# A change to a kernel

A Trainium2 kernel in raw Bass. Each change is traced through the code before it is run; then its result is given, and at the end why.

## The inputs

The reference program's inputs, by name, type and shape:

~~~text
L0_attn_a_x: float32 [8, 512, 256]
L0_attn_a_Wq: float32 [256, 256]
L0_attn_a_Wk: float32 [256, 256]
L0_attn_a_Wv: float32 [256, 256]
L0_attn_a_Wo: float32 [256, 256]
L0_attn_a_Wbeta: float32 [16, 256]
L0_attn_a_rms_weight: float32 [256]
L0_attn_b_wq: float32 [256, 256]
L0_attn_b_bq: float32 [256]
L0_attn_b_wk: float32 [256, 256]
L0_attn_b_bk: float32 [256]
L0_attn_b_wv: float32 [256, 256]
L0_attn_b_bv: float32 [256]
L0_attn_b_wo: float32 [256, 256]
L0_attn_b_bo: float32 [256]
L0_ffn_W_exp: float32 [256, 1024]
L0_ffn_b_exp: float32 [1024]
L0_ffn_up_weights: float32 [10, 512, 2, 2]
L0_ffn_up_bias: float32 [1024]
L0_ffn_down_weights: float32 [10, 512, 2, 2]
L0_ffn_W_con: float32 [1024, 256]
L0_ffn_b_con: float32 [256]
L0_ffn_down_bias: float32 [256]
L1_attn_a_log_dt: float32 [256]
L1_attn_a_log_A_real: float32 [256, 32]
L1_attn_a_A_imag: float32 [256, 32]
L1_attn_a_C_real: float32 [256, 32]
L1_attn_a_C_imag: float32 [256, 32]
L1_attn_a_W: float32 [256, 256]
L1_attn_a_b: float32 [256]
L1_attn_b_W_in: float32 [256, 1288]
L1_attn_b_conv_w: float32 [768, 4]
L1_attn_b_conv_b: float32 [768]
L1_attn_b_dt_bias: float32 [8]
L1_attn_b_A_log: float32 [8]
L1_attn_b_norm_w: float32 [512]
L1_attn_b_W_out: float32 [512, 256]
L1_ffn_weight: float32 [256, 256]
L1_ffn_gate_w: float32 [8, 256]
L1_ffn_lora_U: float32 [8, 16, 256]
L1_ffn_lora_V: float32 [8, 256, 16]
~~~

## The kernel

This version passes the check below. Parts that the changes do not touch are left out, as marked.

~~~python
from contextlib import ExitStack
import concourse.bass as bass
from concourse import mybir
ALU = mybir.AluOpType
ACT = mybir.ActivationFunctionType
F32 = mybir.dt.float32
F32R = mybir.dt.float32r
AX = mybir.AxisListType
P = 128
B, S, D = 8, 512, 256
TPB = S // P
NT = B * TPB
KD = D // P
# ... lines 14 to 16 left out
class Core:
# ... lines 18 to 27 left out
        self.ones = sb("ones", [P, P])
# ... lines 29 to 37 left out
    def halves(self, name, shape, ctx=None):
        return (ctx or self.ctx).enter_context(self.nc.sbuf_tensor(name, shape, F32R))
    def psum(self, name, shape, ctx=None):
        return (ctx or self.ctx).enter_context(self.nc.psum_tensor(name, shape, F32))
    def sem(self, name, ctx=None):
        handle = self.nc.alloc_semaphore(name)
        self.sems.append(handle)
        return handle
# ... lines 46 to 50 left out
def spread(ap, shape, axis):
    return ap.unsqueeze(axis).broadcast_to(shape)
class RowScales:
    def __init__(self, core, tag, ctx):
        self.core = core
# ... lines 56 to 59 left out
        core = self.core
# ... lines 61 to 63 left out
        core = self.core
# ... lines 65 to 74 left out
def row_scales(nc, core, tag, aggregated=False, load=None):
# ... lines 76 to 88 left out
class Butterfly:
# ... lines 90 to 124 left out
    def run(self, nc, pool):
# ... lines 126 to 135 left out
        for n in range(2 * NSTAGE):
            up = n < NSTAGE
            rows = [self.up[:, 0, :], self.up[:, 1, :], self.up_b[:, 0, :]] if up else [
# ... lines 139 to 141 left out
            for r, row in enumerate(rows):
# ... lines 143 to 151 left out
                for o in range(2):
                    t0 = self.t[:, 2 * o, :].rearrange("p (n s) -> p n s", s=s)
                    t1 = self.t[:, 2 * o + 1, :].rearrange("p (n s) -> p n s", s=s)
                    e.tensor_tensor(v[:, :, o, :], t0, t1, ALU.add).then_inc(self.step, 1)
# ... lines 156 to 201 left out
class FeedForward:
# ... lines 203 to 205 left out
    def __init__(self, nc, core, bf, tag, tile, h_lo, psT, psH, psY, back=()):
        self.nc, self.core, self.bf, self.back = nc, core, bf, back
# ... lines 208 to 214 left out
        self.x_hi = tile("x_hi", [P, KD, S], F32R)
        self.x_lo = tile("x_lo", [P, KD, S], F32R)
# ... lines 217 to 219 left out
        sem = lambda n: core.sem(f"{tag}_{n}")
# ... lines 221 to 228 left out
    def tensor(self, pe, between):
# ... lines 230 to 242 left out
        def expand(b, m):
# ... lines 244 to 246 left out
            for k in range(KD):
                first, end = k == 0, k == KD - 1
# ... lines 249 to 252 left out
        def contract(b, j):
# ... lines 254 to 257 left out
            rows = slice(j * P, (j + 1) * P)
# ... lines 259 to 279 left out
    def scalar(self, act, between):
        nc, core, psT, psH, NH = self.nc, self.core, self.psT, self.psH, self.NH
# ... lines 282 to 287 left out
        def take_turned(b):
            for k in range(KD):
# ... lines 290 to 292 left out
                nc.scalar.activation(self.x_hi[:, k, :], psT[k], ACT.Identity).then_inc(self.x_hi_done, 1)
# ... lines 294 to 313 left out
    def vector(self, dve, between, after_rows=lambda b, j: None):
        nc, core, bf, psT, psY, NH = self.nc, self.core, self.bf, self.psT, self.psY, self.NH
        tt = nc.vector.tensor_tensor
        def split_up(k):
            nc.vector.tensor_copy(self.up_hi[:, k, :], bf.up[:, k, :]).then_inc(self.up_hi_done, 1)
            dve.wait_ge(self.up_hi_done, k + 1)
            tt(self.up_lo[:, k, :], bf.up[:, k, :], self.up_hi[:, k, :], ALU.subtract).then_inc(self.up_done, 1)
        def split_down(n):
# ... lines 322 to 324 left out
            tt(self.down[:, half, 1, :], bf.down[:, half, :], self.down[:, half, 0, :],
               ALU.subtract).then_inc(self.down_done, 1)
        def rest_of_turned(b):
            for k in range(KD):
                dve.wait_ge(self.x_hi_done, KD * b + k + 1)
                tt(self.x_lo[:, k, :], psT[k], self.x_hi[:, k, :], ALU.subtract).then_inc(self.x_lo_done, 1)
        def parts_of_hidden(b, m):
# ... lines 332 to 336 left out
            tt(self.h_lo[:, m, :], self.h[:, n % self.RING, :], self.h_hi[:, m, :],
               ALU.subtract).then_inc(self.h_lo_done, 1)
        def add_rows(b, j):
            t = TPB * b + j
            dve.wait_ge(self.xn_done, t + 1)
            tt(core.X[:, t, :], core.X[:, t, :], bf.bias_y[:], ALU.add).then_inc(self.xb_done, 1)
            dve.wait_ge(self.y_ps, t + 1)
            dve.wait_ge(self.xb_done, t + 1)
            tt(core.X[:, t, :], psY[j % 2][:, 0:D], core.X[:, t, :], ALU.add).then_inc(self.x_done, 1)
# ... lines 346 to 408 left out
def mixture_stage(nc, core, mx, tag, beside=None, out=None):
    with ExitStack() as ctx:
        ER = E_LORA * R_LORA
        G = E_LORA
# ... lines 413 to 420 left out
        psG = core.psum(f"{tag}_psG", [P, 2, 512], ctx)
        psB = core.psum(f"{tag}_psB", [P, 2, 2, 2, D], ctx)
        sem = lambda n: core.sem(f"{tag}_{n}", ctx)
# ... lines 424 to 475 left out
        def _(pe):
# ... lines 477 to 497 left out
            def base(b):
                if b >= 2:
                    pe.wait_ge(x_done, 2 * (b - 1))
                for j in range(TPB):
                    for k in range(KD):
                        last = nc.tensor.matmul(psB[:, b % 2, j // 2, j % 2, :], xnT[:, b % 2, k, j * P:(j + 1) * P],
                                                mx.base[:, k, :], start=(k == 0 and j % 2 == 0), stop=False,
                                                skip_group_check=True)
# ... lines 506 to 532 left out
        def _(dve):
            def add_rows(b, h):
# ... lines 535 to 537 left out
                nc.vector.tensor_tensor(core.X[:, t:t + 2, :], psB[:, b % 2, h], core.X[:, t:t + 2, :],
                                        ALU.add).then_inc(x_done, 1)
# ... lines 540 to 549 left out
            for b in range(B):
# ... lines 551 to 555 left out
                nc.vector.tensor_tensor(gate[:], pair[:, :, :, ER:], spread(gmax[:], [P, 2, 2, G], 3),
                                        ALU.subtract).then_inc(shifted, 1)
# ... lines 558 to 560 left out
                nc.vector.tensor_reduce(gsum[:], gate4, AX.X, ALU.add).then_inc(sum_done, 1)
# ... lines 562 to 569 left out
                for h in range(2):
                    nc.vector.tensor_tensor(
                        tg[:, 2 * h:2 * h + 2, :].rearrange("p t (e r) -> p t e r", e=G),
                        pair[:, h, :, 0:ER].rearrange("p t (e r) -> p t e r", e=G),
                        spread(gate[:, h], [P, 2, G, R_LORA], 3), ALU.mult).then_inc(tg_done, 1)
# ... lines 575 to 589 left out
NFT = HB // P
# ... lines 591 to 610 left out
class ConvTaps:
    DT, AR, DR, DI, MAG, SIN, COS, TURN, RN, FR, ABS, T0, T1, NRE, NIM, DEN = range(16)
# ... lines 613 to 636 left out
        self.steps = 0
# ... lines 638 to 707 left out
    def vector(self, nc, dve, b, j):
        v, par, f, idx, g_re, g_im, g_mag = self.v, self.par, self.f, self.idx, self.g_re, self.g_im, self.g_mag
        DT, AR, DR, DI, MAG, SIN, COS, TURN, RN, FR, ABS, T0, T1, NRE, NIM, DEN = (v[:, q, :] for q in range(16))
        AIM, CRE, CIM = (par[:, q, :] for q in (self.AIM, self.CRE, self.CIM))
        tt, ts, stt = nc.vector.tensor_tensor, nc.vector.tensor_scalar, nc.vector.scalar_tensor_tensor
# ... lines 713 to 719 left out
        def step(ins):
            self.steps += 1
            ins.then_inc(self.vec, 1)
            dve.wait_ge(self.vec, self.steps)
# ... lines 724 to 730 left out
        at = (b, j)
# ... lines 732 to 841 left out
def conv_stage(nc, core, lc, tag):
    with ExitStack() as ctx:
# ... lines 844 to 851 left out
        psO = core.psum(f"{tag}_psO", [P, 2, 2, D], ctx)
        sem = lambda n: core.sem(f"{tag}_{n}", ctx)
        xn_done, f_ps, prod_done, part_done, y_done, c_ps, g_done, o_ps, xb_done, x_done, bn_done = (
            sem("xn_done"), sem("f_ps"), sem("prod_done"), sem("part_done"), sem("y_done"), sem("c_ps"),
            sem("g_done"), sem("o_ps"), sem("xb_done"), sem("x_done"), sem("bn_done"))
        block = ctx.enter_context(nc.Block())
        steps = [(ft, blk) for ft in range(NFT) for blk in range(2)]
        tiles = lambda i, b: [(i * 2 + b) * TPB + j for j in range(TPB)]
        @block.scalar
        def _(act):
# ... lines 862 to 871 left out
            for i in range(PAIRS):
                if i + 1 < PAIRS:
                    normalize(i + 1)
                for u in range(2 * KD):
# ... lines 876 to 879 left out
                    nc.scalar.activation(g[:, i % 2, b, k, :], psY[:, u % 2, :], ACT.Gelu).then_inc(g_done, 1)
        @block.tensor
        def _(pe):
# ... lines 883 to 893 left out
            def inverse(i, u):
# ... lines 895 to 898 left out
                pe.wait_ge(g_done, max(4 * i + u - 1, 0))
# ... lines 900 to 905 left out
            def project(i, b):
                pe.wait_ge(g_done, 4 * i + KD * (b + 1))
                pe.wait_ge(x_done, 4 * (2 * i + b))
                for j in range(TPB):
                    for k in range(KD):
                        last = nc.tensor.matmul(psO[:, j // 2, j % 2, :], g[:, i % 2, b, k, j * P:(j + 1) * P],
                                                lc.w[:, k, :], start=(k == 0), stop=(k == KD - 1))
                last.then_inc(o_ps, 1)
# ... lines 914 to 925 left out
        def _(pool):
            def add(out, a, b):
                return nc.gpsimd.tensor_tensor(out, a, b, ALU.add)
            for i in range(PAIRS):
                for s, (ft, blk) in enumerate(steps):
                    halves = lambda q: prod[:, s % 2, q].rearrange("p r c b d -> p r c (b d)")
# ... lines 932 to 934 left out
                    if blk == 0:
                        add(y[:, i % 2, 0, ft], halves(0)[:, :, 0], halves(0)[:, :, 1]).then_inc(y_done, 2)
                        add(y[:, i % 2, 1, ft], halves(1)[:, :, 0], halves(1)[:, :, 1]).then_inc(part_done, 1)
                    else:
                        add(part[:], halves(0)[:, :, 0], halves(0)[:, :, 1]).then_inc(part_done, 1)
                        pool.wait_ge(part_done, 2 * (2 * i + ft + 1))
                        add(y[:, i % 2, 1, ft], y[:, i % 2, 1, ft], part[:]).then_inc(y_done, 2)
                for b in range(2):
                    for t in tiles(i, b):
# ... lines 944 to 946 left out
                        add(core.X[:, t, :], core.X[:, t, :], lc.b[:]).then_inc(xb_done, 1)
        @block.vector
        def _(dve):
# ... lines 950 to 962 left out
            def update(i, b):
                dve.wait_ge(o_ps, 2 * i + b + 1)
                for j, t in enumerate(tiles(i, b)):
                    dve.wait_ge(xb_done, t + 1)
                    nc.vector.tensor_tensor(core.X[:, t, :], psO[:, j // 2, j % 2, :], core.X[:, t, :],
                                            ALU.add).then_inc(x_done, 1)
# ... lines 969 to 994 left out
HD = D // NH
# ... lines 996 to 1004 left out
def distance_attention_stage(nc, core, bf, tag, wq, wk, bq, bk, wv, bv, wo, bo, sel):
    with ExitStack() as ctx:
# ... lines 1007 to 1021 left out
        raw = sbf("raw", [P, S])
# ... lines 1023 to 1037 left out
        psO = core.psum(f"{tag}_psO", [P, 512], ctx)
# ... lines 1039 to 1049 left out
        sem = lambda n: core.sem(f"{tag}_{n}", ctx)
# ... lines 1051 to 1090 left out
        def at(b, per, c):
            r, k = b
            return k * per + c if r is None else r * (2 * per) + (k * per + c)
# ... lines 1094 to 1197 left out
        def _(pe):
# ... lines 1199 to 1232 left out
            def turn_rows(b, own, k):
# ... lines 1234 to 1236 left out
                for j in range(TPB):
                    rows = (xn0 if b is None else xn)[:, j, k * P:(k + 1) * P]
                    last = turn(to[:, j * P:(j + 1) * P], rows, core.ident[:])
                last.then_inc(ring_in, 1)
            def project(b, p):
                to = fill(b, ("pj", p))
                pe.wait_ge(ring_out, nth(b, ("trx", KD - 1)) + 1)
                for k in range(KD):
                    last = mm(to[:], wqk[:, p // KD, k, (p % KD) * P:(p % KD + 1) * P], xnT[:, k, :],
                              start=(k == 0), stop=(k == KD - 1))
                last.then_inc(ring_in, 1)
# ... lines 1248 to 1279 left out
            def body(b, first, last):
                own, par = ago(b, -1), b[1] % 2
                out, prep = not first, not last
                for g in range(NG_H):
# ... lines 1284 to 1341 left out
                    if prep and g == 0:
                        project(b, 1)
# ... lines 1344 to 1373 left out
                    if prep and g == 1:
                        project(b, 3)
            zero = (None, 0)
            def first_batch(b, m):
# ... lines 1378 to 1381 left out
                if (b, m) in ((5, 4), (5, 6), (6, 1), (6, 4)):
                    project(None, ((5, 4), (5, 6), (6, 1), (6, 4)).index((b, m)))
# ... lines 1384 to 1409 left out
        def _(act):
# ... lines 1411 to 1428 left out
            def body(b, first, last):
                for g in range(NG_H):
# ... lines 1431 to 1437 left out
                    if g >= 1 or not first:
# ... lines 1439 to 1457 left out
        def _(pool):
# ... lines 1459 to 1468 left out
            def finish_split(b, own, p):
                pool.wait_ge(ring_out, nth(b, ("pj", p)) + 1)
                core.behind(pool)
                nc.gpsimd.tensor_tensor((sq0 if b is None else sq)[:, p, :], raw[:], raw[:],
# ... lines 1473 to 1478 left out
                nc.gpsimd.tensor_tensor(parts[:, p % 2, 2, :], rest[:], parts[:, p % 2, 1, :],
                                        ALU.subtract).then_inc(split_done, 1)
            def body(b, first, final):
                own, prep = ago(b, -1), not final
                for g in range(NG_H):
# ... lines 1484 to 1489 left out
                    for i in range(HPT):
                        for q in range(TPB):
                            d = dist[:, g % 2, i, q, :]
                            last = nc.gpsimd.tensor_scalar(d, d, -1.0, mq[:, g % 2, i, q:q + 1], ALU.mult, ALU.add)
# ... lines 1494 to 1498 left out
                    if g == 1 and not first:
                        add_bias(ago(b, 1))
            def add_bias(b):
                for j in range(TPB):
                    t = at(b, TPB, j)
                    core.behind(pool)
                    nc.gpsimd.tensor_tensor(core.X[:, t, :], core.X[:, t, :], bo_sb[:], ALU.add).then_inc(xb_done, 1)
# ... lines 1506 to 1510 left out
        def _(dve):
            tt, copy, ts = nc.vector.tensor_tensor, nc.vector.tensor_copy, nc.vector.tensor_scalar
            def scale(first, end, n):
                r = core.rstd[:, first:end]
# ... lines 1515 to 1517 left out
                nc.vector.scalar_tensor_tensor(core.shift[:, first:end], core.mv[:, first:end, 0], -1.0, r,
# ... lines 1519 to 1532 left out
            def take_projection(b, own, p):
# ... lines 1534 to 1537 left out
                ts(raw[:], ps[:], scale, bias, ALU.mult, ALU.add).then_inc(ring_out, 1)
                dve.wait_ge(ring_out, nth(b, ("pj", p)) + 1)
                reach(dve, parts_out[p % 2], at(own, 32, 16 * (p // 2)))
                copy(parts[:, p % 2, 0, :], raw[:]).then_inc(first_done, 1)
# ... lines 1542 to 1544 left out
                tt(rest[:], raw[:], parts[:, p % 2, 0, :], ALU.subtract).then_inc(rest_done, 1)
            def first_length(b, own):
# ... lines 1547 to 1551 left out
                tt(r, ps, lens[:, 0, :], ALU.subtract).then_inc(ring_out, 1)
            def other_lengths(b, own):
# ... lines 1554 to 1557 left out
                tt(lens[:, 2, :], r, lens[:, 1, :], ALU.subtract).then_inc(len_done, 1)
            def take_v(b, own, j):
                ps = drain(b, ("v", j))
                reach(dve, pv_done, at(own, NG_H, -NG_H))
                tt(va[:, own[1] % 2, j, 0:NH * VW].rearrange("p (h c) -> p h c", c=VW)[:, :, 0:HD],
                   ps[:, 0:D].rearrange("p (h d) -> p h d", h=NH), bv_sb[:].rearrange("p (h d) -> p h d", h=NH),
                   ALU.add).then_inc(ring_out, 1)
            def take_sums(b, g):
                dve.wait_ge(pv_done, at(b, NG_H, g + 1))
                copy(oT[:, g, :], psO[:]).then_inc(oT_done, 1)
            def norm_rows(b, own, j):
# ... lines 1569 to 1574 left out
                tt(on[:, j, :].rearrange("p (h d) -> p h d", h=NH), heads_ps[:, :, 0:HD],
                   spread(rec[:], [P, NH, HD], 2), ALU.mult).then_inc(ring_out, 1)
# ... lines 1577 to 1579 left out
            def add_rows(b, own, j):
# ... lines 1581 to 1583 left out
                tt(core.X[:, t, :], ps[:, 0:D], core.X[:, t, :], ALU.add).then_inc(ring_out, 1)
# ... lines 1585 to 1591 left out
            def body(b, first, last):
                own, prior = ago(b, -1), ago(b, 1)
                out, prep = not first, not last
                for g in range(NG_H):
                    clamp(b, b, g, 2)
                    clamp(b, b, g, 3)
                    if g >= 2 or not first:
# ... lines 1599 to 1683 left out
DI = 512
HM, PM = 8, 64
NST = 128
TAPS = 4
NCT = (DI + 2 * NST) // P
KI = DI // P
class StateSpaceWeights:
    def __init__(self, core, w_in, conv_w, conv_b, dt_bias, a_log, norm_w, w_out, upto):
        sb = core.sbuf
# ... lines 1693 to 1698 stand in the diff
        self.nw = sb("sw_nw", [P, KI])
        self.dtb = sb("sw_dtb", [P, HM])
        self.neg_a = sb("sw_neg_a", [P, HM])
# ... lines 1702 to 1707 stand in the diff
        for dst, src in ((self.win[:], w_in.rearrange("(k p) n -> p k n", p=P)),
                         (self.wout[:], w_out.rearrange("(k p) n -> p k n", p=P)),
                         (self.cw[:], conv_w), (self.cb[:], conv_b), (self.nw[:], norm_w),
                         (self.dtb[:], dt_bias.unsqueeze(0).broadcast_to([P, HM])),
                         (self.neg_a[:], a_log.unsqueeze(0).broadcast_to([P, HM])), (self.tri[:], upto)):
            sp.dma_start(dst, src).then_inc(self.loaded, 16)
    def scalar(self, nc, act, b):
        k = b - 2
        if k in range(KD):
            act.wait_ge(self.loaded, 128)
            nc.scalar.activation(self.win_hi[:, k, :], self.win[:, k, :], ACT.Identity).then_inc(self.win_hi_done, 1)
    def vector(self, nc, dve, b):
        k = b - 3
        if k in range(KD):
# ... lines 1722 to 1727 stand in the diff
        sbf = lambda n, s: core.sbuf(f"{tag}_{n}", s, ctx)
        win_hi, win_lo, wout, cw, cb, nw, dtb, neg_a, tri = (
            sw.win_hi, sw.win_lo, sw.wout, sw.cw, sw.cb, sw.nw, sw.dtb, sw.neg_a, sw.tri)
        xn = sbf("xn", [P, TPB, D])
        x_hi = core.halves(f"{tag}_x_hi", [P, KD, S], ctx)
        x_lo = core.halves(f"{tag}_x_lo", [P, KD, S], ctx)
        padded = sbf("padded", [P, NCT, TAPS - 1 + S])
        xbc2 = sbf("xbc", [P, 2, NCT, S])
        z2 = sbf("z", [P, 2, TPB, DI])
        dv2 = sbf("dv", [P, 2, 11, TPB, HM])
        xdt = sbf("xdt", [P, 2, DI])
        xdec = sbf("xdec", [P, 2, DI])
        b_tok = sbf("b_tok", [P, 2, NST])
        gm = sbf("gm", [P, 2, P])
        lt = sbf("lt", [P, 2, HM, P])
        st = sbf("st", [P, DI])
        st2 = sbf("st2", [P, DI])
        yo = sbf("yo", [P, DI])
        y = sbf("y", [P, TPB, DI])
        ybn = sbf("ybn", [P, TPB, 6])
        ymv = sbf("ymv", [P, TPB, 2])
        yr = sbf("yr", [P, TPB])
        yT = sbf("yT", [P, 2, KI, P])
# ... lines 1751 to 1756 stand in the diff
        sem = lambda n: core.sem(f"{tag}_{n}", ctx)
        loaded, cleared, scaled = sw.loaded, sem("cleared"), sem("scaled")
        a_exp = sem("a_exp")
        xn_done, tr_done, x_hi_done, x_lo_done = sem("xn_done"), sem("tr_done"), sem("x_hi_done"), sem("x_lo_done")
        p_ps, p_done, tap, conv_done, silu_done = sem("p_ps"), sem("p_done"), sem("tap"), sem("conv_done"), sem("silu_done")
        dt_ps, dt_step, dt_act, cs_ps = sem("dt_ps"), sem("dt_step"), sem("dt_act"), sem("cs_ps")
        x_ps, g_ps, c_ps = sem("x_ps"), sem("g_ps"), sem("c_ps")
        xdt_done, xdec_done, g_done, l_done, lexp_done, m_done = (
            sem("xdt_done"), sem("xdec_done"), sem("g_done"), sem("l_done"), sem("lexp_done"), sem("m_done"))
        yo_ps, yd_ps, st_ps, yo_done, y_done, st_done, st_step = (
            sem("yo_ps"), sem("yd_ps"), sem("st_ps"), sem("yo_done"), sem("y_done"), sem("st_done"), sem("st_step"))
# ... lines 1768 to 1772 left out
        (XD, AB, RL, DT, A, CS, TOT, DIF, EOUT, DEC, ETOT) = range(11)
# ... lines 1774 to 1778 left out
        def _(pe):
# ... lines 1780 to 1788 left out
            def project(b, v, p):
                if p == 0:
                    pe.wait_ge(x_lo_done, b * KD + 1)
                    pe.wait_ge(x_hi_done, b * KD + KD)
                elif p >= 2:
                    pe.wait_ge(p_done, b * NP_ + (p - 1))
                out = psP[:, p % 2, :]
                if p < NCT:
                    cols = slice(DI + p * P, DI + (p + 1) * P)
                    for k in range(KD):
                        nc.tensor.matmul(out, win_hi[:, k, cols], x_hi[:, k, :], start=(k == 0), stop=False)
                        nc.tensor.matmul(out, win_lo[:, k, cols], x_hi[:, k, :], start=False, stop=False)
                    if p == 0:
                        pe.wait_ge(x_lo_done, b * KD + KD)
                    for k in range(KD):
                        last = nc.tensor.matmul(out, win_hi[:, k, cols], x_lo[:, k, :], start=False, stop=(k == KD - 1))
                else:
                    rows = slice((p - NCT) * P, (p - NCT + 1) * P)
                    for k in range(KD):
                        nc.tensor.matmul(out, x_hi[:, k, rows], win_hi[:, k, 0:DI], start=(k == 0), stop=False)
                        nc.tensor.matmul(out, x_hi[:, k, rows], win_lo[:, k, 0:DI], start=False, stop=False)
                        last = nc.tensor.matmul(out, x_lo[:, k, rows], win_hi[:, k, 0:DI], start=False, stop=(k == KD - 1))
# ... lines 1811 to 1834 stand in the diff
                for p in range(2, NCT):
                    project(0, 0, p)
                sum_dt(0, 0)
                for p in range(NCT, NP_):
                    project(0, 0, p)
            def back(b, u, more):
                at = lambda per, c: b * per + c
                xbc, dv = xbc2[:, u], dv2[:, u]
                if more:
# ... lines 1844 to 1850 stand in the diff
                        pe.wait_ge(st_done, at(TPB - 1, c - 1))
                    elif c:
                        pe.wait_ge(xdt_done, at(TPB, c))
                    elif b:
                        pe.wait_ge(yT_done, at(TPB, 0))
                    for k in range(KI):
                        last = nc.tensor.transpose(psX[:, k * P:(k + 1) * P], xbc[:, k, q], core.ident[:])
                    last.then_inc(x_ps, 1)
                    if c:
                        pe.wait_ge(g_done, at(TPB, c))
                    elif b:
                        pe.wait_ge(x_done, at(TPB, 0))
                    nc.tensor.transpose(psG[:, 0:NST], xbc[:, KI, q], core.ident[:])
                    nc.tensor.matmul(psG[:, NST:2 * NST], xbc[:, KI, q], xbc[:, KI + 1, q],
                                     start=True, stop=True).then_inc(g_ps, 1)
                    if b or c:
                        pe.wait_ge(l_done, at(TPB, c))
                    for h in range(HM):
                        last = nc.tensor.transpose(psC[:, h // 4, (h % 4) * P:(h % 4 + 1) * P],
                                                   dv[:, CS, c, h:h + 1].broadcast_to([P, P]), core.ident[:])
                    last.then_inc(c_ps, 1)
                chunk_inputs(0)
                for c in range(TPB):
                    q = slice(c * P, (c + 1) * P)
                    if more and c == 0:
                        project(b + 1, 1 - u, 0)
                        project(b + 1, 1 - u, 1)
                    if more and c == 1:
# ... lines 1879 to 1896 stand in the diff
                    for h in range(HM):
                        last = nc.tensor.matmul(psY[:, h * PM:(h + 1) * PM], lt[:, c % 2, h, :],
                                                xdt[:, c % 2, h * PM:(h + 1) * PM], start=True, stop=True)
                    last.then_inc(yd_ps, 1)
                def turn_gated(j):
                    pe.wait_ge(yz_done, at(TPB, j + 1))
                    if b or j:
                        pe.wait_ge(yT_done, at(TPB, j))
                    for k in range(KI):
# ... lines 1906 to 1914 stand in the diff
                        turn_gated(j)
                    if more:
                        project(b + 1, 1 - u, NCT + j)
                        if j == 2:
                            sum_dt(b + 1, 1 - u)
                    pe.wait_ge(yT_done, at(TPB, j + 1))
                    if b or j:
                        pe.wait_ge(x_done, at(TPB, j))
                    else:
                        pe.wait_ge(scaled, KI)
                    for k in range(KI):
                        last = nc.tensor.matmul(psG[:, 0:D], yT[:, j % 2, k, :], wout[:, k, :],
# ... lines 1927 to 1930 left out
        def _(act):
# ... lines 1932 to 1939 left out
            def take_rows(b):
                for k in range(KD):
                    act.wait_ge(tr_done, b * KD + (k + 1))
                    a(x_hi[:, k, :], psP[:, k, :], ACT.Identity).then_inc(x_hi_done, 1)
# ... lines 1944 to 1951 left out
                    a(z2[:, v, p - NCT, :], psP[:, p % 2, :], ACT.Silu).then_inc(p_done, 1)
            def silu(b, v, c):
                act.wait_ge(conv_done, b * NCT + (c + 1))
# ... lines 1955 to 1961 stand in the diff
                act.wait_ge(dt_act, b * 6 + 2)
                a(dv[:, AB], dv[:, AB], ACT.Ln, bias=core.ones[:, 0:1]).then_inc(dt_act, 1)
            def front():
# ... lines 1965 to 1977 left out
                normalise(1)
            def back(b, u, more):
                at = lambda per, c: b * per + c
# ... lines 1981 to 1987 stand in the diff
                    act.wait_ge(c_ps, at(TPB, n + 1))
                    if b or n >= 2:
                        act.wait_ge(yd_ps, at(TPB, max(n - 1, 0)))
                    for h in range(HM):
                        last = a(lt[:, n % 2, h, :], psC[:, h // 4, (h % 4) * P:(h % 4 + 1) * P], ACT.Relu,
                                 bias=dv[:, CS, n, h:h + 1], scale=-1.0)
# ... lines 1994 to 2035 left out
        def _(pool):
            tt = nc.gpsimd.tensor_tensor
            nc.gpsimd.memset(padded[:, :, 0:TAPS - 1], 0.0).then_inc(cleared, 1)
            heads = lambda tile: tile.rearrange("p (h q) -> p h q", h=HM)
            for b in range(B):
                at = lambda per, c: b * per + c
                dv = dv2[:, b % 2]
                for c in range(TPB):
                    if c == 0:
                        pool.wait_ge(dt_act, at(6, 6))
                    if c + 1 < TPB:
# ... lines 2047 to 2049 left out
                        tt(heads(xdec[:, c % 2, :]), heads(xdt[:, c % 2, :]),
                           spread(dv[:, DEC, c, :], [P, HM, PM], 2), ALU.mult).then_inc(xdec_done, 1)
                    if 0 < c < TPB - 1:
                        pool.wait_ge(st_done, at(TPB - 1, c))
                        tt(heads(st2[:]), heads(st[:]), spread(dv[:, ETOT, c, :], [P, HM, PM], 2),
                           ALU.mult).then_inc(st_step, 1)
                    pool.wait_ge(lexp_done, at(TPB, c + 1))
                    pool.wait_ge(g_done, at(TPB, c + 1))
                    tt(lt[:, c % 2], lt[:, c % 2], spread(gm[:, c % 2, :], [P, HM, P], 1), ALU.mult).then_inc(m_done, 1)
        @block.vector
        def _(dve):
            tt, ts, stt = nc.vector.tensor_tensor, nc.vector.tensor_scalar, nc.vector.scalar_tensor_tensor
            heads = lambda tile: tile.rearrange("p (h q) -> p h q", h=HM)
            dve.wait_ge(loaded, 128)
            def convolve(b, v, c):
                dve.wait_ge(p_done, b * NP_ + (c + 1))
                src, o = padded[:, c], xbc2[:, v, c, :]
                for j in range(TAPS - 1):
                    if j:
                        dve.wait_ge(tap, b * (NCT * (TAPS - 2)) + (c * (TAPS - 2) + j))
                    last = stt(o, src[:, j:j + S], cw[:, c, j:j + 1], o, ALU.mult, ALU.add)
                    last.then_inc(tap if j < TAPS - 2 else conv_done, 1)
# ... lines 2072 to 2097 stand in the diff
                    dve.wait_ge(x_hi_done, b * KD + k + 1)
                    tt(x_lo[:, k, :], psP[:, k, :], x_hi[:, k, :], ALU.subtract).then_inc(x_lo_done, 1)
            def front():
                rest_of_rows(0)
# ... lines 2102 to 2104 left out
                dt_biased(0, 0)
# ... lines 2106 to 2111 left out
            def back(b, u, more):
                at = lambda per, c: b * per + c
                dv = dv2[:, u]
                def chunk_inputs(c):
# ... lines 2116 to 2121 left out
                    tt(heads(xdt[:, c % 2, :]), heads(psX[:]), spread(dv[:, DT, c, :], [P, HM, PM], 2),
# ... lines 2123 to 2126 left out
                    nc.vector.tensor_copy(b_tok[:, c % 2, :], psG[:, 0:NST])
                    tt(gm[:, c % 2, :], psG[:, NST:2 * NST], tri[:], ALU.mult).then_inc(g_done, 1)
                def output_from_state(c):
                    dve.wait_ge(yo_ps, at(TPB - 1, c))
                    dve.wait_ge(dt_act, at(6, 6))
                    tt(heads(yo[:]), heads(psO[:]), spread(dv[:, EOUT, c, :], [P, HM, PM], 2),
                       ALU.mult).then_inc(yo_done, 1)
                def state(c):
                    dve.wait_ge(st_ps, at(TPB - 1, c + 1))
                    if c:
                        dve.wait_ge(st_step, at(TPB - 2, c))
                        tt(st[:], psX[:], st2[:], ALU.add).then_inc(st_done, 1)
                    else:
                        nc.vector.tensor_copy(st[:], psX[:]).then_inc(st_done, 1)
                def output(c):
                    dve.wait_ge(yd_ps, at(TPB, c + 1))
                    if c:
                        dve.wait_ge(yo_done, at(TPB - 1, c))
                        tt(y[:, c, :], psY[:], yo[:], ALU.add).then_inc(y_done, 1)
# ... lines 2146 to 2154 left out
                    stt(y[:, c, :], y[:, c, :], ymv[:, c, 0:1], z2[:, u, c, :], ALU.subtract, ALU.mult).then_inc(yz_done, 1)
                if more:
                    rest_of_rows(b + 1)
                chunk_inputs(0)
                chunk_inputs(1)
                for c in range(TPB):
                    if c + 1 < TPB:
                        state(c)
                    output(c)
                    if c + 2 < TPB:
                        chunk_inputs(c + 2)
                    if c + 1 < TPB:
                        output_from_state(c + 1)
                        if more:
                            convolve(b + 1, 1 - u, c)
                if more:
                    dt_biased(b + 1, 1 - u)
                dve.wait_ge(yroot_done, at(1, 1))
                nc.vector.reciprocal(yr[:], yr[:]).then_inc(yr_done, 1)
                dve.wait_ge(yr_done, at(1, 1))
                for j in range(TPB):
                    t = at(TPB, j)
                    if more and j < 3:
                        convolve(b + 1, 1 - u, 3 + j)
                    dve.wait_ge(o_ps, at(TPB, j + 1))
                    stt(core.X[:, t, :], psG[:, 0:D], yr[:, j:j + 1], core.X[:, t, :], ALU.mult, ALU.add).then_inc(x_done, 1)
# ... lines 2181 to 2191 left out
def delta_inputs(nc, core, tag, x, ident, w_qk, w_vb, feat, tok_nbk, beside, cleared):
    with ExitStack() as ctx:
# ... lines 2194 to 2209 left out
        sem = lambda n: core.sem(f"{tag}_{n}", ctx)
# ... lines 2211 to 2236 left out
        def _(sp):
# ... lines 2238 to 2246 left out
            rows = tok_nbk.rearrange("(j p) g i f -> j p i g f", p=P)
# ... lines 2248 to 2253 left out
            for n in range(NB + 1):
                o = n - 1
                if n:
                    sp.wait_ge(nbk_done, o + 1)
                    for i in range(2):
                        sp.dma_start(rows[o // 2][:, 2 * (o % 2) + i],
# ... lines 2260 to 2401 left out
        def _(pool):
            def normalise(n):
# ... lines 2404 to 2408 left out
                for q in range(4):
                    t = (4 * g + q) * TPB + j
                    nc.gpsimd.tensor_scalar(xn[:, q, :], core.X[:, t, :], core.rstd[:, t:t + 1], core.shift[:, t:t + 1],
                                            ALU.mult, ALU.add).then_inc(xn_done, 1)
            nc.gpsimd.memset(core.ones[:], 1.0).then_inc(const_done, 1)
# ... lines 2414 to 2430 left out
        def _(dve):
# ... lines 2432 to 2437 left out
            def squares(n, q):
                dve.wait_ge(sq_done, 4 * n + q + 1)
                nc.vector.tensor_reduce(ss[:, n % 2].rearrange("p (j h) -> p j h", j=4)[:, q, :],
                                        sqr[:, q % 2, :].rearrange("p (h d) -> p h d", d=HD),
                                        AX.X, ALU.add).then_inc(ss_done, 1)
# ... lines 2443 to 2466 left out
            for n in range(NB + 1):
                if n == 1:
                    scales(2)
                if n:
# ... lines 2471 to 2473 left out
                    nc.vector.tensor_scalar(ss[:, u], ss[:, u], EPS_D, None, ALU.add).then_inc(inv_step, 1)
# ... lines 2475 to 2478 left out
                    for q in range(4):
                        q3 = qk[:, u, q, :].rearrange("p (h d) -> p h d", d=HD)
                        tt(q3, q3, spread(inv[:, q, :], [P, 2 * NH, HD], 2), ALU.mult).then_inc(norm_done, 1)
# ... lines 2482 to 2513 left out
    def at(self, per, n):
        return self.n * per + n
# ... lines 2516 to 2528 left out
def delta_scan(nc, core, tag, kx, feat, tok_nbk, wo, rms_w, masks, beside):
    with ExitStack() as ctx:
        sbf = lambda n, s: core.sbuf(f"{tag}_{n}", s, ctx)
        G, Q, H = 4, 32, 2
# ... lines 2533 to 2569 left out
        psO = psDO[0][:, 256:512].rearrange("p (j g t) -> p j g t", j=G, g=G)
# ... lines 2571 to 2573 left out
        sem = lambda n: core.sem(f"{tag}_{n}", ctx)
# ... lines 2575 to 2598 left out
        def _(sp):
# ... lines 2600 to 2607 left out
            def load_kx(c):
                for h in range(2 * G):
                    rows = slice(h * HD, (h + 1) * HD)
                    sp.dma_start(flat(kx[rows, h]), k_d[c][rows].rearrange("p j n -> p (j n)")).then_inc(kx_in, 16)
# ... lines 2612 to 2664 left out
        def _(pe):
# ... lines 2666 to 2713 left out
            def turn(ch, more):
# ... lines 2715 to 2720 left out
                for g in range(G):
                    for j in range(G):
                        last = mm(psB[strip(j), :, 8 * g:8 * g + 8].rearrange("p t h -> p h t"),
                                  wg[:, G * j + g].rearrange("p x t -> p (x t)"), kx[:, :, j, ch.u, g, :], start=True, stop=True,
                                  skip_group_check=True)
# ... lines 2726 to 2735 left out
                for h in range(H):
                    for j in range(G):
                        for g in range(G):
                            last = mm(psD[h][strip(g), j].rearrange("p i t -> p (i t)"),
                                      wtm[:, G * j + g].rearrange("p e t -> p (e t)"),
                                      core.ident[:, h * 64:(h + 1) * 64], start=(j == 0), stop=False,
                                      skip_group_check=True)
# ... lines 2743 to 2861 left out
        def _(dve):
# ... lines 2863 to 2873 left out
            def solve(ch):
# ... lines 2875 to 2877 left out
                for p in range(CT // 2):
# ... lines 2879 to 2885 left out
                    else:
                        first, row, col = ((lo - 3) * 48 + (s - 2) * 8 + 7, 48, 8) if s < 8 else (
# ... lines 2888 to 2895 left out
                        red(window(al, at(lo, s), [[AL + 1, nx], [AL, nt]]),
                            window(pb, first - s, [[row + col, nx], [row, nt], [1, s + 1]]), AX.X, ALU.add).then_inc(sol, 1)
                        n += 1
                    if nx == 2:
                        step(n)
                        own_col = window(al, at(lo + 1, lo), [[AL, nt - 1], [1, 1]])
                        stt(own_col, window(bg, CT + s + (lo + 1) * Q, [[Q, nt - 1], [1, 1]]),
                            window(al, at(lo, s), [[1, 1]]), own_col, ALU.mult, ALU.add).then_inc(sol, 1)
# ... lines 2904 to 2907 left out
            def tile_add(y, u):
# ... lines 2909 to 2912 left out
                stt(core.X[:, t, :], (psY, al)[u][:, 0:D], r[:, u:u + 1], core.X[:, t, :], ALU.mult,
                    ALU.add).then_inc(x_done, 1)
# ... lines 2915 to 2923 left out
            def turn(ch, more):
# ... lines 2925 to 2931 left out
                if ch.n:
                    ch.wait(dve, x_ps, 1, 1)
                    tt(residual, vT[:, :, ch.u], psX, ALU.subtract).then_inc(wt_done, 1)
# ... lines 2935 to 2980 left out
def hybrid_layers_program(nc, x, ident, w_qk, w_vb, d_wo, rms_w, par, before, own,
# ... lines 2982 to 2986 left out
    with ExitStack() as ctx:
        core = Core(nc, ctx)
        tok_nbk = nc.dram_tensor("tok_nbk", [S, 4, 4, P], F32).ap()
# ... lines 2990 to 3015 left out
        sw = StateSpaceWeights(core, w_in, conv_w, conv_b, dt_bias, a_log, norm_w, w_out, upto)
# ... lines 3017 to 3031 left out
    par, before, own = delta_constants()
# ... lines 3033 to 3063 left out
~~~

## The check

Each version is built for the chip and then run in the instruction-level simulator with its race detector on. The run must end, and the outputs must be finite and agree with the reference within bounds. A version can fail by a data race, a semaphore race, a deadlock, NaN or inf, wrong values, a read of memory that it has not written, or a refusal by the build. The simulator fills memory that was never written with NaN and refuses most reads of bytes that still belong to an earlier tile.

## Change 1, to the kernel above

~~~diff
--- before.py
+++ after.py
@@ -1693,6 +1693,7 @@
         WIN = 2 * DI + 2 * NST + HM
         self.win = sb("sw_win", [P, KD, WIN])
         self.win_hi, self.win_lo = core.halves("sw_win_hi", [P, KD, WIN]), core.halves("sw_win_lo", [P, KD, WIN])
+        self.wdt = core.halves("sw_wdt", [P, KD, 2, HM])
         self.wout = sb("sw_wout", [P, KI, D])
         self.cw = sb("sw_cw", [P, NCT, TAPS])
         self.cb = sb("sw_cb", [P, NCT])
@@ -1702,6 +1703,7 @@
         self.tri = sb("sw_tri", [P, P])
         self.loaded = core.sem("sw_loaded")
         self.win_hi_done, self.win_done = core.sem("sw_win_hi_done"), core.sem("sw_win_done")
+        self.wdt_hi_done, self.wdt_done = core.sem("sw_wdt_hi_done"), core.sem("sw_wdt_done")
         self.sources = (w_in, conv_w, conv_b, dt_bias, a_log, norm_w, w_out, upto)
     def load(self, sp):
         w_in, conv_w, conv_b, dt_bias, a_log, norm_w, w_out, upto = self.sources
@@ -1722,6 +1724,12 @@
             dve.wait_ge(self.win_hi_done, k + 1)
             nc.vector.tensor_tensor(self.win_lo[:, k, :], self.win[:, k, :], self.win_hi[:, k, :],
                                     ALU.subtract).then_inc(self.win_done, 1)
+        if b == B - 3:
+            steps = self.win[:, :, 2 * DI + 2 * NST:]
+            nc.vector.tensor_copy(self.wdt[:, :, 0, :], steps).then_inc(self.wdt_hi_done, 1)
+            dve.wait_ge(self.wdt_hi_done, 1)
+            nc.vector.tensor_tensor(self.wdt[:, :, 1, :], steps, self.wdt[:, :, 0, :],
+                                    ALU.subtract).then_inc(self.wdt_done, 1)
 def state_space_stage(nc, core, tag, sw):
     with ExitStack() as ctx:
         WIN = 2 * DI + 2 * NST + HM
@@ -1751,6 +1759,7 @@
         psP = core.psum(f"{tag}_psP", [P, 2, 512], ctx)
         psX = core.psum(f"{tag}_psX", [P, 512], ctx)
         psG = core.psum(f"{tag}_psG", [P, 512], ctx)
+        psDT, psCS = psG[:, D:D + 2 * TPB * HM], psG[:, D + 2 * TPB * HM:D + 4 * TPB * HM]
         psC = core.psum(f"{tag}_psC", [P, 2, 512], ctx)
         psY = core.psum(f"{tag}_psY", [P, 512], ctx)
         psO = core.psum(f"{tag}_psO", [P, 512], ctx)
@@ -1811,24 +1820,27 @@
                 last.then_inc(p_ps, 1)
             def project_dt(b):
                 for j in range(TPB):
-                    rows, out = slice(j * P, (j + 1) * P), psO[:, j * HM:(j + 1) * HM]
+                    rows = slice(j * P, (j + 1) * P)
+                    both, first = psDT[:, j * 2 * HM:(j + 1) * 2 * HM], psDT[:, j * 2 * HM:j * 2 * HM + HM]
                     for k in range(KD):
-                        dt_hi, dt_lo = win_hi[:, k, WIN - HM:WIN], win_lo[:, k, WIN - HM:WIN]
-                        nc.tensor.matmul(out, x_hi[:, k, rows], dt_hi, start=(k == 0), stop=False)
-                        nc.tensor.matmul(out, x_hi[:, k, rows], dt_lo, start=False, stop=False)
-                        last = nc.tensor.matmul(out, x_lo[:, k, rows], dt_hi, start=False, stop=(k == KD - 1))
+                        nc.tensor.matmul(both, x_hi[:, k, rows], sw.wdt[:, k].rearrange("p u h -> p (u h)"),
+                                         start=(k == 0), stop=(k == KD - 1), skip_group_check=True)
+                    for k in range(KD):
+                        last = nc.tensor.matmul(first, x_lo[:, k, rows], sw.wdt[:, k, 0, :], start=False,
+                                                stop=(k == KD - 1), skip_group_check=True)
                 last.then_inc(dt_ps, 1)
             def sum_dt(b, v):
                 steps = dv2[:, v, A].rearrange("p c h -> p (c h)")
-                pe.wait_ge(dt_step, b * 7 + 4)
-                nc.tensor.matmul(psO[:, 64:64 + TPB * HM], tri[:], steps, start=True, stop=True)
-                nc.tensor.matmul(psO[:, 128:128 + TPB * HM], core.ones[:], steps,
+                pe.wait_ge(dt_step, b * 8 + 5)
+                nc.tensor.matmul(psCS[:, 0:TPB * HM], tri[:], steps, start=True, stop=True)
+                nc.tensor.matmul(psCS[:, TPB * HM:2 * TPB * HM], core.ones[:], steps,
                                  start=True, stop=True).then_inc(cs_ps, 1)
             def front():
                 for k in range(KD):
                     turn_rows(0, k)
                 pe.wait_ge(loaded, 128)
                 pe.wait_ge(sw.win_done, KD)
+                pe.wait_ge(sw.wdt_done, 1)
                 for p in range(2):
                     project(0, 0, p)
                 project_dt(0)
@@ -1844,7 +1856,7 @@
                     for k in range(KD):
                         turn_rows(b + 1, k)
                 pe.wait_ge(silu_done, at(NCT, NCT))
-                pe.wait_ge(dt_step, at(7, 7))
+                pe.wait_ge(dt_step, at(8, 8))
                 def chunk_inputs(c):
                     q = slice(c * P, (c + 1) * P)
                     if c >= 2:
@@ -1879,18 +1891,22 @@
                         project(b + 1, 1 - u, 2)
                     if c + 1 < TPB:
                         chunk_inputs(c + 1)
+                    if more and c == TPB - 1:
+                        project(b + 1, 1 - u, 2 + c)
                     if c:
                         pe.wait_ge(st_done, at(TPB - 1, c))
                         if c >= 2:
                             pe.wait_ge(yo_done, at(TPB - 1, c - 1))
                         nc.tensor.matmul(psO[:], xbc[:, KI + 1, q], st[:], start=True, stop=True).then_inc(yo_ps, 1)
-                    if more and c:
+                    if more and 0 < c < TPB - 1:
                         project(b + 1, 1 - u, 2 + c)
                     if c + 1 < TPB:
                         pe.wait_ge(xdec_done, at(TPB - 1, c + 1))
                         pe.wait_ge(xdt_done, at(TPB, c + 2))
                         nc.tensor.matmul(psX[:], b_tok[:, c % 2, :], xdec[:, c % 2, :],
                                          start=True, stop=True).then_inc(st_ps, 1)
+                    if more and c == 0:
+                        project_dt(b + 1)
                     pe.wait_ge(m_done, at(TPB, c + 1))
                     if b or c:
                         pe.wait_ge(y_done, at(TPB, c))
@@ -1906,9 +1922,6 @@
                         last = nc.tensor.transpose(psX[:, k * P:(k + 1) * P], y[:, j, k * P:(k + 1) * P], core.ident[:])
                     last.then_inc(yT_ps, 1)
                 turn_gated(0)
-                if more:
-                    pe.wait_ge(yo_done, at(TPB - 1, TPB - 1))
-                    project_dt(b + 1)
                 turn_gated(1)
                 for j in range(TPB):
                     if j >= 2:
@@ -1955,7 +1968,7 @@
                 a(xbc2[:, v, c, :], xbc2[:, v, c, :], ACT.Silu, bias=cb[:, c:c + 1]).then_inc(silu_done, 1)
             def softplus(b, v):
                 dv = dv2[:, v]
-                act.wait_ge(dt_step, b * 7 + 1)
+                act.wait_ge(dt_step, b * 8 + 2)
                 a(dv[:, AB], dv[:, XD], ACT.Abs).then_inc(dt_act, 1)
                 act.wait_ge(dt_act, b * 6 + 1)
                 a(dv[:, AB], dv[:, AB], ACT.Exp, scale=-1.0).then_inc(dt_act, 1)
@@ -1981,7 +1994,7 @@
                 dv = dv2[:, u]
                 if more:
                     take_rows(b + 1)
-                act.wait_ge(dt_step, at(7, 7))
+                act.wait_ge(dt_step, at(8, 8))
                 for o, i in ((EOUT, CS), (DEC, DIF), (ETOT, TOT)):
                     a(dv[:, o], dv[:, i], ACT.Exp).then_inc(dt_act, 1)
                 def decays(n):
@@ -2072,26 +2085,27 @@
             def dt_biased(b, v):
                 dv = dv2[:, v]
                 dve.wait_ge(dt_ps, b + 1)
-                raw = psO[:, 0:TPB * HM].rearrange("p (c h) -> p c h", h=HM)
-                tt(dv[:, XD], raw, spread(dtb[:], [P, TPB, HM], 1), ALU.add).then_inc(dt_step, 1)
-                dve.wait_ge(dt_step, b * 7 + 1)
+                raw = psDT.rearrange("p (c u h) -> p c u h", u=2, h=HM)
+                tt(dv[:, XD], raw[:, :, 0, :], spread(dtb[:], [P, TPB, HM], 1), ALU.add).then_inc(dt_step, 1)
+                dve.wait_ge(dt_step, b * 8 + 1)
+                tt(dv[:, XD], raw[:, :, 1, :], dv[:, XD], ALU.add).then_inc(dt_step, 1)
+                dve.wait_ge(dt_step, b * 8 + 2)
                 ts(dv[:, RL], dv[:, XD], 0.0, None, ALU.max).then_inc(dt_step, 1)
             def dt_decay(b, v):
                 dv = dv2[:, v]
-                dve.wait_ge(dt_step, b * 7 + 2)
+                dve.wait_ge(dt_step, b * 8 + 3)
                 dve.wait_ge(dt_act, b * 6 + 3)
                 dve.wait_ge(a_exp, 1)
                 tt(dv[:, DT], dv[:, RL], dv[:, AB], ALU.add).then_inc(dt_step, 1)
-                dve.wait_ge(dt_step, b * 7 + 3)
+                dve.wait_ge(dt_step, b * 8 + 4)
                 stt(dv[:, A], dv[:, DT], -1.0, spread(neg_a[:], [P, TPB, HM], 1), ALU.mult, ALU.mult).then_inc(dt_step, 1)
             def dt_sums(b, v):
                 dv = dv2[:, v]
                 dve.wait_ge(cs_ps, b + 1)
-                cs = psO[:, 64:64 + TPB * HM].rearrange("p (c h) -> p c h", h=HM)
-                tot = psO[:, 128:128 + TPB * HM].rearrange("p (c h) -> p c h", h=HM)
-                nc.vector.tensor_copy(dv[:, CS], cs).then_inc(dt_step, 1)
-                nc.vector.tensor_copy(dv[:, TOT], tot).then_inc(dt_step, 1)
-                dve.wait_ge(dt_step, b * 7 + 6)
+                sums = psCS.rearrange("p (u c h) -> p u c h", u=2, h=HM)
+                nc.vector.tensor_copy(dv[:, CS], sums[:, 0]).then_inc(dt_step, 1)
+                nc.vector.tensor_copy(dv[:, TOT], sums[:, 1]).then_inc(dt_step, 1)
+                dve.wait_ge(dt_step, b * 8 + 7)
                 tt(dv[:, DIF], dv[:, TOT], dv[:, CS], ALU.subtract).then_inc(dt_step, 1)
             def rest_of_rows(b):
                 for k in range(KD):
~~~

### Trace

1. The diff, hunk by hunk.
- New SBUF tile `sw_wdt`, F32R, [128, 2, 2, 8]; new semaphores `wdt_hi_done`, `wdt_done`.
- `StateSpaceWeights.vector` at `b == B - 3` = 5: copies `win[:, :, 1280:1288]` into `wdt[:, :, 0, :]`, then writes the remainder into `wdt[:, :, 1, :]`.
- `psDT` = `psG[:, 256:320]`, `psCS` = `psG[:, 320:384]`. `psG` is [128, 512] fp32, one bank.
- `project_dt` writes `psDT` instead of `psO`, 16 columns per j. `sum_dt` writes `psCS` and waits `dt_step` at `b * 8 + 5`.
- PE `front` waits `sw.wdt_done`; PE and ACT `back` wait `at(8, 8)`.
- PE chunk loop: at c = 3 `project(b + 1, 1 - u, 5)` moves ahead of the `psO` matmul; `project_dt(b + 1)` moves into c = 0.
- The old `project_dt(b + 1)` after `turn_gated(0)` goes, with its wait on `yo_done`.
- `softplus` waits `b * 8 + 2`; `dt_biased` gains one add; `dt_decay` and `dt_sums` waits are renumbered, and `dt_sums` reads `psCS`.

2. `wdt`. WIN = 1024 + 256 + 8 = 1288, so `steps` is 8 columns by 2 k, matching `wdt[:, :, 0, :]`. Growth is 128 bytes per partition. Is `win` loaded before the copy? At b = 3 and 4 the same engine ran `dve.wait_ge(self.win_hi_done, k + 1)`, behind ACT's `act.wait_ge(self.loaded, 128)`, so b = 5 comes later. The read of `wdt[:, :, 0, :]` follows `dve.wait_ge(self.wdt_hi_done, 1)`. PE reads it after `pe.wait_ge(sw.wdt_done, 1)`. The caller of `vector(nc, dve, b)` is left out. The F32R vector copy has the form of `tensor_copy(self.up_hi[:, k, :], ...)`, whose tile declaration is left out.

3. `dt_step` count per batch: `dt_biased` gives 1, 2, 3; `dt_decay` 4, 5; `dt_sums` 6, 7, 8. `softplus` needs XD final: 2. `dt_decay` needs RL: 3; then DT: 4. `sum_dt` needs A: 5. DIF needs both copies: 7, and copy 2 is the increment that reaches it. `at(8, 8)` for b = 0, 3, 7 is 8, 32, 64, the last step of each batch. All increments come from DVE, and the numbers agree.

4. Accumulation in `psDT`. For j = 0: `both` = columns 256:272, `start=(k == 0)` clears the bank's bits, k = 1 adds. `first` = 256:264 with `start=False` adds where those bits are set. j = 1 (272:288) and j = 3 (304:320) clear bits only after the earlier group has finished; the Trainium skill, "PSUM — Partial Sum Buffer", states that such a clear leaves data in place. The sum x_hi·w_hi + x_lo·w_hi sits in u = 0, x_hi·w_lo in u = 1, and `dt_biased` adds both. The arithmetic is the same as before. The other `psG` groups (g matmul, output projection) are issued wholly before or after on PE, so none is left half open.

5. Do `psDT` and `psCS` overlap other `psG` bytes? `chunk_inputs` uses 0:128 and 128:256, the output projection 0:256. Addresses are disjoint, but all lie in one bank on all 128 partitions. That same skill page states that two engines touching one bank and quadrant at once collide even on disjoint columns, so each new PE write needs an order against every DVE read of `psG`.

6. `front`, b = 0. `project_dt(0)` writes `psG`, DVE reads after `dve.wait_ge(dt_ps, 1)`. `sum_dt(0, 0)` waits `dt_step` 5, past the `psDT` reads (1, 2). `dt_sums` waits `cs_ps`. PE's first `chunk_inputs(0)` write to `psG` is behind `pe.wait_ge(dt_step, at(8, 8))` = 8. The front is ordered.

7. `back`, b = 0, c = 0, PE order:
- `chunk_inputs(0)`, g_ps = 1.
- `project(1, 1, 0)`, `project(1, 1, 1)`.
- `chunk_inputs(1)`: `pe.wait_ge(xdt_done, 1)`, transposes to `psX`, `pe.wait_ge(g_done, 1)`, writes `psG[:, 0:256]`, g_ps = 2.
- `pe.wait_ge(xdec_done, 1)`, `pe.wait_ge(xdt_done, 2)`, matmul into `psX`.
- `project_dt(1)` writes `psG[:, 256:320]` with no wait of its own.

DVE order in `chunk_inputs(1)`: `tt(heads(xdt[:, c % 2, :]), heads(psX[:]), ...)`, which signals `xdt_done` = 2, then `tensor_copy(b_tok[:, c % 2, :], psG[:, 0:NST])` and `tt(gm[:, c % 2, :], psG[:, NST:2 * NST], tri[:], ALU.mult).then_inc(g_done, 1)`, g_done = 2.

Is `project_dt(1)` behind those two `psG` reads? PE has seen g_done = 1 only, the reads of chunk 0. `xdt_done` = 2 fires on an instruction placed before the chunk 1 reads. `xdec_done` = 1 comes from Pool at c = 0; its waits (lines 2047 to 2049) are left out, but its operands are `xdt[:, 0]` and `dv[:, DEC]`, and Pool's printed `g_done` wait comes after it and asks only `at(TPB, c + 1)` = 1. `l_done` is ACT's. `m_done` is waited after `project_dt`. Among PE's waits, the one for g_done = 2 appears only in `chunk_inputs(2)` at c = 1. So the PE writes of `project_dt(1)` and the DVE reads of `psG[:, 0:256]` are unordered in the same bank. Both are released by nearly the same event, `xdt_done` = 2, so they overlap in time as well. For b = 3 the values are g_done 13 seen against 14 needed, for b = 6, 25 against 26.

8. The read side, `dt_biased(b + 1, 1 - u)` after DVE's c loop. It reads `psDT` after `output(3)`, y_done = 4. PE's next `psG` write is the output projection j = 0, behind `pe.wait_ge(yT_done, 1)` and, for b > 0, `x_done` at `at(TPB, 0)`. The yT chain starts from `yz_done`, which the stt at line 2155 raises; whether that lies inside `output(c)` is in the left-out lines 2146 to 2154, and the source of `yroot_done` is left out too. No printed PE wait names `dt_step` 9 or 10 before that write, so this is a second possible bank conflict.

9. `sum_dt(1, 1)` at j == 2. It writes `psG[:, 320:384]` after `dt_step` 13 only. The wait `pe.wait_ge(x_done, at(TPB, j))` = 2 comes after it. DVE's `stt(core.X[:, t, :], psG[:, 0:D], ...)` for j = 1 reads the bank at that time; where `dt_decay` runs relative to it is not printed. `dt_sums` then reads `psCS` while the j = 3 projection may write 0:256. Both are further suspects, later than step 7.

10. Deadlock? `project_dt(b + 1)` needs `x_hi`, `x_lo`, already awaited by `project(b + 1, 1 - u, 0)` (`x_lo_done` at `b * KD + KD`). At c = 3, `project(1, 1, 5)` waits `p_done` at NP_ + 4 as before, and only the `psO` matmul slips behind it; DVE's `convolve(b + 1, 1 - u, 2)` follows `output_from_state(3)`. Whether ACT needs conv_done 3 before p = 3's copy is in left-out lines. The removed `yo_done` wait guarded `psO`, which `project_dt` no longer writes.

11. Weighing. Counts, shapes and values hold (steps 2 to 4). The first fault is step 7: an unordered PE write and DVE read in the `psG` bank, present on every schedule from batch 0, chunk 0. Steps 8 and 9 are possible repeats; a hang from step 10 would come later and rests on unprinted lines. The forecast is a PSUM bank conflict reported as a data race.

Verdict before the run: it fails with a data race (chance of passing: 7 in 100).

### Result

The version failed with a data race.

~~~text
PsumBankConflict: PSUM bank conflict (core 0): PE WRITE(s1_psG) and the earlier DVE READ(s1_psG) both use PSUM bank 3, partitions 0-31, and nothing orders them: the earlier instruction is DVE instruction #3260 and engine PE is only synchronized with DVE instructions through #3258.
Prior Instruction I-29194 : DVE TensorTensor out=[dt.float32@s1_gm_set+128:[[256, 128], [1, 128]]] in=[dt.float32@s1_psG_set+128:[[512, 128], [1, 128]], dt.float32@sw_tri_set:[[128, 128], [1, 128]]] op=AluOpType.mult  update:S[s1_g_done]++1
Current Instruction I-25875 :  PE Matmult out=[dt.float32@s1_psG_set+256:[[512, 128], [1, 16]]] in=[dt.float32r@sw_wdt_set:[[32, 128], [1, 16]], dt.float32r@s1_x_hi_set:[[1024, 128], [1, 128]]] start_tensor_calc=True stop_tensor_calc=False tile_size=(128, 128) tile_position=(0, 0) 
~~~

## Trying a fix

Step 7: the write at `s1_psG` +256 is `project_dt(1)`; DVE #3260 is chunk 1's `gm` read, two past #3258. PE needs `g_done` 2. Steps 8 and 9 need the `psDT` reads awaited and `psCS` in `psO`, since `dt_sums`' caller is left out.

~~~diff
--- before.py
+++ after.py
@@ -1760,8 +1760,9 @@
         psX = core.psum(f"{tag}_psX", [P, 512], ctx)
         psG = core.psum(f"{tag}_psG", [P, 512], ctx)
-        psDT, psCS = psG[:, D:D + 2 * TPB * HM], psG[:, D + 2 * TPB * HM:D + 4 * TPB * HM]
+        psDT = psG[:, D:D + 2 * TPB * HM]
         psC = core.psum(f"{tag}_psC", [P, 2, 512], ctx)
         psY = core.psum(f"{tag}_psY", [P, 512], ctx)
         psO = core.psum(f"{tag}_psO", [P, 512], ctx)
+        psCS = psO[:, 0:2 * TPB * HM]
         sem = lambda n: core.sem(f"{tag}_{n}", ctx)
         loaded, cleared, scaled = sw.loaded, sem("cleared"), sem("scaled")
@@ -1907,4 +1908,5 @@
                                          start=True, stop=True).then_inc(st_ps, 1)
                     if more and c == 0:
+                        pe.wait_ge(g_done, at(TPB, 2))
                         project_dt(b + 1)
                     pe.wait_ge(m_done, at(TPB, c + 1))
@@ -1929,4 +1931,6 @@
                     if more:
                         project(b + 1, 1 - u, NCT + j)
+                        if j == 0:
+                            pe.wait_ge(dt_step, at(8, 10))
                         if j == 2:
                             sum_dt(b + 1, 1 - u)
~~~

Chunk 1's reads precede `project_dt`; `at(8, 10)` puts both next-batch `psDT` reads before the first output projection. `psCS` in `psO` is written after `dt_step` 5, behind the last `yo` read, and read before `at(8, 8)` releases the next state matmul. DVE reaches both awaited counts without a later PE instruction. The remaining risk is a hang from the moved `project(b + 1, 1 - u, 5)`, which rests on left-out ACT lines, so passing is likely. Chance of passing: 85 in 100.

The patched version passed the check.

The pass bears out step 7: with `g_done` 2 awaited, no conflict was reported. It cures the fault in the simulator; the patched version was not run on a chip. The `dt_step` wait and the `psCS` move were not tested alone. "need" is too strong for both on the printed lines: steps 8 and 9 rest on left-out lines. The patch gives up the change's move of the sums into `psG`; the early `project_dt` stays.

## Why change 1 failed

The deciding rule is in the Trainium skill, "PSUM — Partial Sum Buffer": two engines on one bank and quadrant collide even on disjoint columns. A chip would be harmed when the two overlap: status 1004 and wrong data in the colliding read. Before the change, PE writes that shared the bank with these DVE reads stood behind waits on `g_done`, on `x_done`, or on `m_done`, which Pool raises after its own `g_done` wait.

The trace in hindsight. Step 7 decided it, and its values 13/14 and 25/26 recount correctly. Its "so they overlap in time as well" is not shown: the message reports only a missing order, and a matmul into `psX` stands between the release and `project_dt(1)`.

Steps 2, 8, 9 and 10 rested on left-out lines, as did step 7's aside on `xdec_done`. The message settles that aside: PE's synchronization with DVE stops short of the read. The build accepted the F32R copy into `wdt`.

Steps 8 and 9 were not reached, since the check stopped earlier. The patched version closes both, one by a wait on `dt_step`, the other by returning the sums to `psO`; its pass does not show whether either was a real conflict. It keeps step 10's reordering, and it ended, which closes the hang doubt in the simulator only.

To carry over. When a matmul output is moved into spare columns of a PSUM bank that another engine reads, list every access that engine makes to that bank in the same partition quadrants. Check that each PE write is ordered against each of them. Where the access comes first, the order may come from its own semaphore, from one raised after it, or through a chain of waits; an increment from an instruction just before the access does not give it.
